# Embedding sums, pairwise field products and a three-layer network

A Trainium2 kernel in raw Bass, and a series of changes to it. Each change is traced through the code, then its result is given.

The kernel scores 2048 rows in four chunks of 512: it finds the embedding sum of each of 39 fields, forms all pairwise products of the sums, and feeds them with 16 dense inputs through three dense layers. Small tables are summed once on the vector engine, split into three bf16 parts, and looked up by one-hot matmuls followed by a masked pick; the other tables are fetched row by row with indirect DMAs, two of them moving to one-hot lookup after the first chunk. For each of six row blocks `k` the tensor queue's `select` fills the PSUM banks `pa` and `pb`, the scalar queue copies `pa` to `factor`, the vector queue's `multiply` writes `z`, the scalar queue rounds it to `z_hi`, and `remainder` writes `z_lo` for the first-layer matmuls. Each queue is a separate program; the tensor and vector queues handle the next chunk's lookups in the gaps of the current chunk's first layer. Ordering between queues comes from hand-placed semaphores, most of whose awaited values are computed from the chunk `c` and the block `k` or group `g`.

## The inputs

The reference program's inputs, by name, type and shape:

~~~text
dense_ctx: float32 [2048, 16]
ids: int32 [2048, 39]
tbl_0: float32 [125000, 64]
tbl_1: float32 [1000, 64]
tbl_2: float32 [1250, 64]
tbl_3: float32 [1000, 64]
tbl_4: float32 [125000, 64]
tbl_5: float32 [125000, 64]
tbl_6: float32 [1250, 64]
tbl_7: float32 [12500, 64]
tbl_8: float32 [12500, 64]
tbl_9: float32 [12500, 64]
tbl_10: float32 [1000, 64]
tbl_11: float32 [1250, 64]
tbl_12: float32 [1000, 64]
tbl_13: float32 [12500, 64]
tbl_14: float32 [12500, 64]
tbl_15: float32 [1250, 64]
tbl_16: float32 [1000, 64]
tbl_17: float32 [12500, 64]
tbl_18: float32 [1250, 64]
tbl_19: float32 [1000, 64]
tbl_20: float32 [1000, 64]
tbl_21: float32 [1000, 64]
tbl_22: float32 [1250, 64]
tbl_23: float32 [1000, 64]
tbl_24: float32 [1000, 64]
tbl_25: float32 [12500, 64]
tbl_26: float32 [1250, 64]
tbl_27: float32 [1000, 64]
tbl_28: float32 [1000, 64]
tbl_29: float32 [1000, 64]
tbl_30: float32 [1000, 64]
tbl_31: float32 [1000, 64]
tbl_32: float32 [1000, 64]
tbl_33: float32 [1000, 64]
tbl_34: float32 [1250, 64]
tbl_35: float32 [12500, 64]
tbl_36: float32 [1000, 64]
tbl_37: float32 [1000, 64]
tbl_38: float32 [1000, 64]
W_top1: float32 [757, 512]
b_top1: float32 [512]
W_top2: float32 [512, 256]
b_top2: float32 [256]
W_top3: float32 [256, 1]
~~~

## The kernel

This version passes the check below.

~~~python
from contextlib import ExitStack
import concourse.bass as bass
from concourse import mybir
ALU = mybir.AluOpType
ACT = mybir.ActivationFunctionType
AX = mybir.AxisListType
F32 = mybir.dt.float32
BF16 = mybir.dt.bfloat16
F32R = mybir.dt.float32r
I32 = mybir.dt.int32
FIRST = 0
P = 128
BATCH = 2048
CHUNK = 512
CHUNKS = BATCH // CHUNK
TILES = CHUNK // P
DIM = 64
FIELDS = 39
DENSE = 16
VOCAB = [125000, 1000, 1250, 1000, 125000, 125000, 1250, 12500, 12500, 12500, 1000, 1250, 1000, 12500, 12500,
         1250, 1000, 12500, 1250, 1000, 1000, 1000, 1250, 1000, 1000, 12500, 1250, 1000, 1000, 1000, 1000,
         1000, 1000, 1000, 1250, 12500, 1000, 1000, 1000]
SHELVES = 125
SPLIT = 112
W8, W10, WMID = 8, 10, 100
F8 = [f for f in range(FIELDS) if VOCAB[f] == SHELVES * W8]
F10 = [f for f in range(FIELDS) if VOCAB[f] == SHELVES * W10]
EARLY = F8 + F10
LARGE = [f for f in range(FIELDS) if VOCAB[f] > SHELVES * WMID]
MIDDLE = [f for f in range(FIELDS) if VOCAB[f] == SHELVES * WMID]
NMID = 2
LATE = LARGE + MIDDLE
ORDER = EARLY + LATE
NE, NL = len(EARLY), len(LATE)
NFETCH = NL - NMID
NHOT = NE + NMID
LANE = 32
PER_GROUP = P // LANE
GROUPS = NE // PER_GROUP
GROUP_W = [W8 if ORDER[g * PER_GROUP] in F8 else W10 for g in range(GROUPS)]
G8 = GROUP_W.count(W8)
BATCHES = [(0, 3), (3, G8), (G8, GROUPS)]
PARTS = 3
RE, RL = PARTS * NE, PARTS * NL
PIECE = 25
PIECES = WMID // PIECE
STAGES = 4
PAIRS = FIELDS * (FIELDS - 1) // 2
EARLY_PAIRS = NE * (NE - 1) // 2
KCH = 6
KROWS = [P, P, EARLY_PAIRS - 2 * P, P, P, PAIRS - EARLY_PAIRS + DENSE - 2 * P]
H1, H2 = 512, 256
M1, M2 = H1 // P, H2 // P
ROUND = 12582912.0
QR_ROWS = CHUNKS * NHOT
C_PART, C_J8, C_J10, C_INV, C_OFF, C_NEGW = range(6)
O_SUM = 0
O_E1 = O_SUM + GROUPS * RE
O_E2 = O_E1 + KCH * P
O_L1 = O_E2 + 3 * P
O_L2 = O_L1 + P
O_ID = O_L2 + 3 * P
O_SLOT = O_ID + P
NCONST = O_SLOT + WMID
MID_TILES = min(TILES, CHUNK // (NMID * WMID))
MID_STEPS = {1: [0], 2: [0, 2], 4: [0, 2, 4, 6]}[TILES // MID_TILES]
GROUP_STEPS = [7, 9, 11, 13, 15, 17, 19]
SUM_STEPS = GROUP_STEPS[1:] + [21]
ROW_STEPS = {2: 2, 3: 3}
NEXT_ROW_STEPS = {0: 15, 1: 23}
HOT_STEPS = {3: 10, 4: 12, 5: 14, 6: 16}
AHEAD = 3
PIECE_STEPS = [12, 15, 18, 20, 22]
ZRING = 3
def build_tower(nc, ids_rows, ids_cols, dense_t, tab8, tab10, late_tables, w1, w2, columns, fconst, bconst, out):
    assert EARLY_PAIRS <= 3 * P and sum(KROWS) == w1.shape[0] and QR_ROWS <= P
    with ExitStack() as ctx:
        def sb(name, shape, dt):
            return ctx.enter_context(nc.sbuf_tensor(name, shape, dt))
        def ps(name):
            return ctx.enter_context(nc.psum_tensor(name, [P, CHUNK], F32))
        def sem(name):
            return ctx.enter_context(nc.semaphore(name))
        shelf_dram = nc.dram_tensor("shelf_scratch", (CHUNKS, NHOT, CHUNK), BF16, kind="Internal").ap()
        slot_dram = nc.dram_tensor("slot_scratch", (CHUNKS, NHOT, CHUNK), BF16, kind="Internal").ap()
        fc = sb("fc", [P, 6], F32)
        bc = sb("bc", [P, NCONST], BF16)
        shelf_h = sb("shelf_h", [QR_ROWS, CHUNK], BF16)
        slot_h = sb("slot_h", [QR_ROWS, CHUNK], BF16)
        idc = sb("idc", [P, CHUNKS * TILES * NL], I32)
        idx = sb("idx", [P, TILES, NL], I32)
        mid_shelf = sb("mid_shelf", [P, CHUNKS * TILES, NMID], F32)
        mid_slot = sb("mid_slot", [P, CHUNKS * TILES * NMID], F32)
        stage = sb("stage", [P, STAGES, PER_GROUP * W10 * DIM], F32)
        tsum = sb("tsum", [P, NE, W10], F32)
        trest = sb("trest", [P, NE, W10], F32)
        tparts = sb("tparts", [P, NE, LANE], BF16)
        msum = sb("msum", [P, NMID, WMID], F32)
        mrest = sb("mrest", [P, NMID, WMID], F32)
        mparts = sb("mparts", [P, NMID, PARTS, WMID], BF16)
        shelf_b = sb("shelf_b", [P, NHOT, CHUNK], BF16)
        slot_b = sb("slot_b", [P, GROUPS, CHUNK], BF16)
        onehot = sb("onehot", [P, NHOT, CHUNK], BF16)
        picked = sb("picked", [P, GROUPS, CHUNK], BF16)
        mid_picked = sb("mid_picked", [P, MID_TILES * NMID, WMID], F32)
        rows = sb("rows", [P, TILES, NL, DIM], F32)
        rsum = sb("rsum", [P, TILES, NL], F32)
        rrest = sb("rrest", [P, 2, TILES, NL], F32)
        rparts = sb("rparts", [P, TILES, PARTS, NL], BF16)
        s_early = sb("s_early", [RE, CHUNK], BF16)
        s_late = sb("s_late", [RL, CHUNK], BF16)
        factor = sb("factor", [P, CHUNK], F32)
        z = sb("z", [P, CHUNK], F32)
        idr = factor[0:QR_ROWS, :].bitcast(I32)
        shelf_f = z[0:QR_ROWS, :]
        z_hi = sb("z_hi", [P, ZRING, CHUNK], F32R)
        z_lo = sb("z_lo", [P, ZRING, CHUNK], F32R)
        dense = sb("dense", [DENSE, CHUNK], F32)
        w1_hi = sb("w1_hi", [P, KCH, H1], F32R)
        w1_lo = sb("w1_lo", [P, KCH, H1], F32R)
        w2_sb = sb("w2_sb", [P, M1, H2], F32)
        cols = sb("cols", [P, 2 * M2 + M1], F32)
        w3_sb, b1_sb, b2_sb = cols[:, 0:M2], cols[:, M2:M2 + M1], cols[:, M2 + M1:]
        hidden = sb("hidden", [P, M1 + M2, CHUNK], F32)
        w1_raw = hidden
        h1, h2 = hidden[:, 0:M1, :], hidden[:, M1:, :]
        y_sb = sb("y_sb", [1, CHUNK], F32)
        look = ps("look")
        early = ps("early")
        pa = ps("pa")
        pb = ps("pb")
        ph = [ps(f"ph{m}") for m in range(M1)]
        FIRST_BANKS = [look, ph[3]]
        SPREAD_BANKS = ph[0:3]
        sum_w = bc[:, O_SUM:O_E1].rearrange("p (g s) -> p g s", g=GROUPS)
        ident = bc[:, O_ID:O_ID + P]
        slots = bc[:, O_SLOT:NCONST]
        ids_in = sem("ids_in")
        consts_in = sem("consts_in")
        bconst_in = sem("bconst_in")
        select_in = sem("select_in")
        idc_in = sem("idc_in")
        dense_in = sem("dense_in")
        w1_in = sem("w1_in")
        w2_in = sem("w2_in")
        w1_rounded = sem("w1_rounded")
        w1_split = sem("w1_split")
        stage_in = [sem(f"stage_in{i}") for i in range(STAGES)]
        stage_summed = sem("stage_summed")
        shelf_calc = sem("shelf_calc")
        shelf_spread = sem("shelf_spread")
        shelf_copied = sem("shelf_copied")
        shelf_ready = sem("shelf_ready")
        slot_ready = sem("slot_ready")
        mid_calc = sem("mid_calc")
        scratch_shelf = sem("scratch_shelf")
        scratch_slot = sem("scratch_slot")
        shelf_in = [sem(f"shelf_in{g}") for g in range(GROUPS + 1)]
        slot_in = [sem(f"slot_in{n}") for n in range(PER_GROUP)]
        zeroed = sem("zeroed")
        table_split = sem("table_split")
        tparts_ready = sem("tparts_ready")
        mid_split = sem("mid_split")
        mparts_ready = sem("mparts_ready")
        onehot_ready = sem("onehot_ready")
        mid_onehot_ready = sem("mid_onehot_ready")
        looked_up = sem("looked_up")
        picked_ready = sem("picked_ready")
        mid_looked_up = sem("mid_looked_up")
        mid_ready = sem("mid_ready")
        idx_ready = sem("idx_ready")
        rows_in = [sem(f"rows_in{t}") for t in range(TILES)]
        rows_summed = [sem(f"rows_summed{t}") for t in range(TILES)]
        row_split = sem("row_split")
        rparts_ready = sem("rparts_ready")
        early_acc = sem("early_acc")
        early_ready = sem("early_ready")
        late_acc = sem("late_acc")
        late_ready = sem("late_ready")
        selected = sem("selected")
        factor_ready = sem("factor_ready")
        z_product = sem("z_product")
        dense_placed = sem("dense_placed")
        z_hi_ready = sem("z_hi_ready")
        z_lo_ready = sem("z_lo_ready")
        h1_acc = sem("h1_acc")
        h1_ready = sem("h1_ready")
        h2_acc = sem("h2_acc")
        h2_ready = sem("h2_ready")
        y_acc = sem("y_acc")
        y_ready = sem("y_ready")
        y_out = sem("y_out")
        block = ctx.enter_context(nc.Block())
        @block.sync
        def _(sp):
            sp.dma_start(idr[:, :], ids_rows).then_inc(ids_in, 16)
            sp.dma_start(fc[:, :], fconst).then_inc(consts_in, 16)
            def to_stage(use, n, src):
                if use >= STAGES:
                    sp.wait_ge(stage_summed, use - STAGES + 1)
                for a, b in ((0, SPLIT), (SPLIT, SHELVES)):
                    sp.dma_start(stage[a:b, use % STAGES, 0:n], src[a:b, :]).then_inc(stage_in[use % STAGES], 16)
            def load_group(g):
                n = PER_GROUP * GROUP_W[g] * DIM
                to_stage(g, n, tab8[:, g * n:(g + 1) * n] if g < G8 else tab10[:, (g - G8) * n:(g - G8 + 1) * n])
            def load_shelves(c, first, last):
                for g in range(first, last):
                    a, b = g * PER_GROUP, min((g + 1) * PER_GROUP, NHOT)
                    sp.dma_start(shelf_b[:, a:b, :],
                                 shelf_dram[bass.ds(c, 1), a:b, :].rearrange("c f n -> c (f n)").partition_broadcast(P)
                                 ).then_inc(shelf_in[g], 16)
            def load_slots(c):
                for lane in range(PER_GROUP):
                    sp.dma_start(slot_b[lane * LANE:(lane + 1) * LANE, :, :],
                                 slot_dram[bass.ds(c, 1), 0:NE, :].rearrange("c (g l) n -> l c g n", l=PER_GROUP)[lane]
                                 .partition_broadcast(LANE)).then_inc(slot_in[lane], 16)
            load_group(0)
            load_group(1)
            sp.wait_ge(slot_ready, 1)
            sp.dma_start(slot_dram.rearrange("c f n -> (c f) n"), slot_h[:, :]).then_inc(scratch_slot, 16)
            load_group(2)
            sp.dma_start(bc[:, 0:O_ID], bconst[:, 0:O_ID]).then_inc(select_in, 16)
            sp.dma_start(shelf_dram.rearrange("c f n -> (c f) n"), shelf_h[:, :]).then_inc(scratch_shelf, 16)
            sp.wait_ge(scratch_slot, 16)
            load_slots(0)
            for g in range(3, GROUPS):
                load_group(g)
            a = 0
            for k in range(KCH):
                for r0, r1 in ((0, SPLIT), (SPLIT, KROWS[k])):
                    sp.dma_start(w1_raw[r0:r1, k, :], w1[a + r0:a + r1, :]).then_inc(w1_in, 16)
                a += KROWS[k]
            sp.dma_start(w2_sb[:, :, :], w2.rearrange("(k p) n -> p k n", p=P)).then_inc(w2_in, 16)
            sp.wait_ge(scratch_shelf, 16)
            sp.wait_ge(onehot_ready, GROUPS)
            load_shelves(1, 0, 3)
            sp.wait_ge(picked_ready, GROUPS)
            load_slots(1)
            sp.wait_ge(rows_in[TILES - 1], 16 * NL)
            load_shelves(1, 3, GROUPS + 1)
            for i in range(NMID):
                for q in range(PIECES):
                    src = late_tables[NFETCH + i].rearrange("(q r) d -> q (r d)", q=SHELVES)
                    to_stage(GROUPS + i * PIECES + q, PIECE * DIM, src[:, q * PIECE * DIM:(q + 1) * PIECE * DIM])
            with sp.Fori(2, CHUNKS) as c:
                sp.wait_ge(onehot_ready, c * GROUPS)
                load_shelves(c, 0, GROUPS)
                sp.wait_ge(mid_onehot_ready, c - 1)
                load_shelves(c, GROUPS, GROUPS + 1)
                sp.wait_ge(picked_ready, c * GROUPS)
                load_slots(c)
        @block.gpsimd
        def _(pool):
            pool.dma_start(idc[:, :], ids_cols).then_inc(idc_in, 16)
            pool.wait_ge(idc_in, 16)
            def fetch(c, t, fields):
                pool.tensor_copy(idx[:, t, 0:fields], idc[:, bass.ds((c * TILES + t) * NL, fields)]
                                 ).then_inc(idx_ready, 1)
                pool.wait_ge(idx_ready, c * TILES + t + 1)
                pool.nop(nofuse=True)
                for k in range(fields):
                    pool.indirect_dma_start(rows[:, t, k, :], None, late_tables[k],
                                            bass.IndirectOffsetOnAxis(ap=idx[:, t, k:k + 1], axis=0)
                                            ).then_inc(rows_in[t], 16)
            for t in range(TILES):
                fetch(0, t, NL)
            with pool.Fori(1, CHUNKS) as c:
                for t in range(TILES):
                    pool.wait_ge(rows_summed[t], c)
                    fetch(c, t, NFETCH)
        def rows_landed(c, first):
            return 16 * NL if first else 16 * NL + 16 * NFETCH * c
        @block.vector
        def _(dve):
            dve.wait_ge(ids_in, 16)
            dve.wait_ge(consts_in, 16)
            dve.tensor_scalar(shelf_f[:, :], idr[:, :], fc[0:QR_ROWS, C_INV:C_INV + 1],
                              fc[0:QR_ROWS, C_OFF:C_OFF + 1], ALU.mult, ALU.add).then_inc(shelf_calc, 1)
            dve.wait_ge(shelf_calc, 1)
            dve.tensor_scalar(shelf_h[:, :], shelf_f[:, :], ROUND, ROUND, ALU.add,
                              ALU.subtract).then_inc(shelf_ready, 1)
            dve.wait_ge(shelf_ready, 1)
            dve.scalar_tensor_tensor(out=slot_h[:, :], in0=shelf_h[:, :], scalar=fc[0:QR_ROWS, C_NEGW:C_NEGW + 1],
                                     in1=idr[:, :], op0=ALU.mult, op1=ALU.add).then_inc(slot_ready, 1)
            dve.memset(tparts[:, :, :], 0.0).then_inc(zeroed, 1)
            dve.wait_ge(idc_in, 16)
            mid_ids = idc[:, :].rearrange("p (t k) -> p t k", k=NL)[:, :, NFETCH:NL]
            dve.tensor_scalar(mid_shelf[:, :, :], mid_ids, 1.0 / WMID, 0.5 / WMID - 0.5, ALU.mult,
                              ALU.add).then_inc(mid_calc, 1)
            dve.wait_ge(mid_calc, 1)
            dve.tensor_scalar(mid_shelf[:, :, :], mid_shelf[:, :, :], ROUND, ROUND, ALU.add,
                              ALU.subtract).then_inc(mid_calc, 1)
            dve.wait_ge(mid_calc, 2)
            dve.scalar_tensor_tensor(out=mid_slot[:, :].rearrange("p (t k) -> p t k", k=NMID),
                                     in0=mid_shelf[:, :, :], scalar=-float(WMID), in1=mid_ids, op0=ALU.mult,
                                     op1=ALU.add).then_inc(mid_calc, 1)
            def split(value, rest, part, calc, base, done):
                dve.tensor_copy(part(0), value).then_inc(calc, 1)
                dve.wait_ge(calc, base + 1)
                dve.tensor_tensor(rest(0), value, part(0), ALU.subtract).then_inc(calc, 1)
                dve.wait_ge(calc, base + 2)
                dve.tensor_copy(part(1), rest(0)).then_inc(calc, 1)
                dve.wait_ge(calc, base + 3)
                dve.tensor_tensor(rest(1), rest(0), part(1), ALU.subtract).then_inc(calc, 1)
                dve.wait_ge(calc, base + 4)
                dve.tensor_copy(part(2), rest(1)).then_inc(done, 1)
            def sum_stage(use, n, o):
                dve.wait_ge(stage_in[use % STAGES], 32 * (use // STAGES + 1))
                dve.tensor_reduce(o, stage[0:SHELVES, use % STAGES, 0:n * DIM].rearrange("p (r d) -> p r d", d=DIM),
                                  AX.X, ALU.add).then_inc(stage_summed, 1)
            def onehots(c, g):
                a, b = g * PER_GROUP, min((g + 1) * PER_GROUP, NHOT)
                if c is FIRST:
                    dve.wait_ge(shelf_copied, b)
                else:
                    dve.wait_ge(shelf_in[g], 16 * c)
                dve.tensor_scalar(onehot[0:SHELVES, a:b, :], shelf_b[0:SHELVES, a:b, :],
                                  fc[0:SHELVES, C_PART:C_PART + 1], None, ALU.is_equal
                                  ).then_inc(onehot_ready if g < GROUPS else mid_onehot_ready, 1)
            def pick(c, g, bank):
                if g == 0:
                    for lane in range(PER_GROUP):
                        dve.wait_ge(slot_in[lane], 16 * (c + 1))
                dve.wait_ge(looked_up, c * GROUPS + g + 1)
                j = C_J8 if GROUP_W[g] == W8 else C_J10
                dve.scalar_tensor_tensor(out=picked[:, g, :], in0=slot_b[:, g, :], scalar=fc[:, j:j + 1],
                                         in1=bank[:, :], op0=ALU.is_equal, op1=ALU.mult).then_inc(picked_ready, 1)
            def pick_middle(c, r):
                dve.wait_ge(mid_looked_up, (c - 1) * (TILES // MID_TILES) + r + 1)
                if r == 0:
                    dve.wait_ge(mid_calc, 3)
                else:
                    dve.wait_ge(mid_ready, ((c - 1) * TILES + r * MID_TILES) * NMID)
                for n in range(MID_TILES):
                    t = r * MID_TILES + n
                    for i in range(NMID):
                        at = n * NMID + i
                        dve.scalar_tensor_tensor(out=mid_picked[:, at, :], in0=slots,
                                                 scalar=mid_slot[:, bass.ds((c * TILES + t) * NMID + i, 1)],
                                                 in1=look[:, at * WMID:(at + 1) * WMID], op0=ALU.is_equal,
                                                 op1=ALU.mult, accum_out=rsum[:, t, NFETCH + i:NFETCH + i + 1]
                                                 ).then_inc(mid_ready, 1)
            def sum_rows(c, t, first):
                n = NL if first else NFETCH
                dve.wait_ge(rows_in[t], rows_landed(c, first))
                dve.tensor_reduce(rsum[:, t, 0:n], rows[:, t, 0:n, :], AX.X, ALU.add).then_inc(rows_summed[t], 1)
            def split_rows(c, first):
                for t in range(TILES):
                    dve.wait_ge(rows_summed[t], c + 1)
                if not first:
                    dve.wait_ge(mid_ready, c * TILES * NMID)
                split(rsum[:, :, :], lambda i: rrest[:, i, :, :], lambda i: rparts[:, :, i, :], row_split, 4 * c,
                      rparts_ready)
            def multiply(c, k):
                if not (k == 0 and c is FIRST):
                    dve.wait_ge(z_lo_ready, c * KCH + k)
                dve.wait_ge(factor_ready, c * KCH + k + 1)
                dve.tensor_tensor(z[0:KROWS[k], :], factor[0:KROWS[k], :], pb[0:KROWS[k], :],
                                  ALU.mult).then_inc(z_product, 1)
            def remainder(c, k):
                dve.wait_ge(z_hi_ready, c * KCH + k + 1)
                dve.tensor_tensor(z_lo[0:KROWS[k], k % ZRING, :], z[0:KROWS[k], :],
                                  z_hi[0:KROWS[k], k % ZRING, :].bitcast(F32), ALU.subtract).then_inc(z_lo_ready, 1)
            def sum_group(g):
                w = GROUP_W[g]
                sum_stage(g, PER_GROUP * w, tsum[0:SHELVES, g * PER_GROUP:(g + 1) * PER_GROUP, 0:w])
            def split_groups(n):
                a, b = BATCHES[n]
                w = GROUP_W[a]
                dve.wait_ge(stage_summed, b)
                if n == 0:
                    dve.wait_ge(zeroed, 1)
                fa, fb = a * PER_GROUP, b * PER_GROUP
                split(tsum[0:SHELVES, fa:fb, 0:w], lambda i: (trest, tsum)[i][0:SHELVES, fa:fb, 0:w],
                      lambda i: tparts[0:SHELVES, fa:fb, i * w:(i + 1) * w], table_split, 4 * n, tparts_ready)
            for g in (0, 1, 2):
                sum_group(g)
                onehots(FIRST, g)
            split_groups(0)
            for g in (3, 4):
                onehots(FIRST, g)
            for g in (0, 1):
                pick(0, g, FIRST_BANKS[g % 2])
            sum_group(3)
            pick(0, 2, FIRST_BANKS[0])
            onehots(FIRST, 5)
            sum_group(4)
            split_groups(1)
            onehots(FIRST, 6)
            sum_group(5)
            for g in (3, 4):
                pick(0, g, FIRST_BANKS[g % 2])
            sum_group(6)
            split_groups(2)
            for g in (5, 6):
                pick(0, g, FIRST_BANKS[g % 2])
            def split_w1(k):
                dve.wait_ge(w1_rounded, k + 1)
                dve.tensor_tensor(w1_lo[0:KROWS[k], k, :], w1_raw[0:KROWS[k], k, :],
                                  w1_hi[0:KROWS[k], k, :].bitcast(F32), ALU.subtract).then_inc(w1_split, 1)
            split_w1(0)
            sum_rows(0, 0, True)
            multiply(FIRST, 0)
            split_w1(1)
            remainder(0, 0)
            sum_rows(0, 1, True)
            multiply(0, 1)
            split_w1(2)
            remainder(0, 1)
            def sum_middle(n):
                i, q = divmod(n, PIECES)
                sum_stage(GROUPS + n, PIECE, msum[0:SHELVES, i, q * PIECE:(q + 1) * PIECE])
                if q == PIECES - 1:
                    dve.wait_ge(stage_summed, GROUPS + n + 1)
                    split(msum[0:SHELVES, i, :], lambda n: (mrest, msum)[n][0:SHELVES, i, :],
                          lambda n: mparts[0:SHELVES, i, n, :], mid_split, 4 * i, mparts_ready)
            def step(c, first=False, last=False):
                if not first and not last:
                    for g in range(AHEAD):
                        onehots(c + 1, g)
                for k in range(KCH):
                    if first and k >= 1 and k + 2 < KCH:
                        split_w1(k + 2)
                    for m in range(M1):
                        at = k * M1 + m
                        if not last:
                            if at == 4 and first:
                                onehots(c + 1, 0)
                            if at in GROUP_STEPS:
                                g = GROUP_STEPS.index(at)
                                if g + 1 < GROUPS and first:
                                    onehots(c + 1, g + 1)
                                pick(c + 1, g, look)
                            for g in HOT_STEPS:
                                if at == HOT_STEPS[g] and not first:
                                    onehots(c + 1, g)
                            if at == 22:
                                onehots(c + 1, GROUPS)
                        if m == {1: 1}.get(k, 1) and 0 < k < KCH - 1:
                            remainder(c, k + 1)
                        for t in ROW_STEPS:
                            if at == ROW_STEPS[t]:
                                sum_rows(c, t, first)
                        for t in NEXT_ROW_STEPS:
                            if at == NEXT_ROW_STEPS[t] and not last:
                                sum_rows(c + 1, t, False)
                        if at in MID_STEPS and not first:
                            pick_middle(c, MID_STEPS.index(at))
                        if at == 3:
                            split_rows(c, first)
                        if first and at in PIECE_STEPS:
                            sum_middle(PIECE_STEPS.index(at))
                    if k < 4:
                        multiply(c, k + 2)
                if not last:
                    pieces = list(range(len(PIECE_STEPS), NMID * PIECES)) if first else []
                    multiply(c + 1, 0)
                    for n in pieces[0:1]:
                        sum_middle(n)
                    remainder(c + 1, 0)
                    multiply(c + 1, 1)
                    for n in pieces[1:2]:
                        sum_middle(n)
                    remainder(c + 1, 1)
                    for n in pieces[2:]:
                        sum_middle(n)
            step(0, first=True)
            with dve.Fori(1, CHUNKS - 1) as c:
                step(c)
            step(CHUNKS - 1, last=True)
        @block.scalar
        def _(act):
            act.dma_start(bc[:, O_ID:], bconst[:, O_ID:]).then_inc(bconst_in, 16)
            act.dma_start(dense[:, :], dense_t[:, 0:CHUNK]).then_inc(dense_in, 16)
            act.dma_start(cols[:, :], columns).then_inc(w2_in, 16)
            for f in range(NE):
                act.wait_ge(shelf_spread, f + 1)
                act.copy(shelf_b[:, f, :], SPREAD_BANKS[f % 3][:, :]).then_inc(shelf_copied, 1)
            act.wait_ge(w1_in, 16 * 2 * KCH)
            for k in range(KCH):
                act.copy(w1_hi[0:KROWS[k], k, :], w1_raw[0:KROWS[k], k, :]).then_inc(w1_rounded, 1)
            def round_z(c, k, last=False):
                act.wait_ge(selected, c * KCH + k + 1)
                act.copy(factor[0:KROWS[k], :], pa[0:KROWS[k], :]).then_inc(factor_ready, 1)
                act.wait_ge(z_product, c * KCH + k + 1)
                if k == KCH - 1:
                    act.wait_ge(dense_in, 16 * (c + 1))
                    act.copy(z[0:DENSE, :], dense[:, :]).then_inc(dense_placed, 1)
                    act.wait_ge(dense_placed, c + 1)
                    if not last:
                        act.dma_start(dense[:, :], dense_t[:, bass.ds((c + 1) * CHUNK, CHUNK)]).then_inc(dense_in, 16)
                act.copy(z_hi[0:KROWS[k], k % ZRING, :], z[0:KROWS[k], :]).then_inc(z_hi_ready, 1)
            act.wait_ge(early_acc, 1)
            act.copy(s_early[:, :], early[0:RE, :]).then_inc(early_ready, 1)
            act.wait_ge(w2_in, 32)
            round_z(0, 0)
            round_z(0, 1)
            def step(c, first=False, last=False):
                for k in range(KCH):
                    if k == 1:
                        act.wait_ge(late_acc, c + 1)
                        act.copy(s_late[:, :], look[0:RL, :]).then_inc(late_ready, 1)
                    if k < 4:
                        round_z(c, k + 2, last)
                for m in range(M1):
                    if m == M2 and not last:
                        act.wait_ge(early_acc, c + 2)
                        act.copy(s_early[:, :], early[0:RE, :]).then_inc(early_ready, 1)
                    act.wait_ge(h1_acc, c * M1 + m + 1)
                    act.activation(h1[:, m, :], ph[m][:, :], ACT.Relu, bias=b1_sb[:, m:m + 1]).then_inc(h1_ready, 1)
                if not last:
                    round_z(c + 1, 0)
                    round_z(c + 1, 1)
                for m in range(M2):
                    act.wait_ge(h2_acc, c * M2 + m + 1)
                    act.activation(h2[:, m, :], ph[m][:, :], ACT.Relu, bias=b2_sb[:, m:m + 1]).then_inc(h2_ready, 1)
                act.wait_ge(y_acc, c + 1)
                if not first:
                    act.wait_ge(y_out, 16 * c)
                act.copy(y_sb[:, :], ph[2][0:1, :]).then_inc(y_ready, 1)
                act.wait_ge(y_ready, c + 1)
                act.dma_start(out[:, bass.ds(c * CHUNK, CHUNK)], y_sb[:, :]).then_inc(y_out, 16)
            step(0, first=True)
            with act.Fori(1, CHUNKS - 1) as c:
                step(c)
            step(CHUNKS - 1, last=True)
            act.wait_ge(y_out, 16 * CHUNKS)
        @block.tensor
        def _(pe):
            pe.wait_ge(bconst_in, 16)
            def lookup(c, g, bank):
                pe.wait_ge(onehot_ready, c * GROUPS + g + 1)
                for lane in range(PER_GROUP):
                    f = g * PER_GROUP + lane
                    mm = pe.matmul(bank[lane * LANE:(lane + 1) * LANE, :], tparts[0:SHELVES, f, :],
                                   onehot[0:SHELVES, f, :], start=True, stop=True)
                mm.then_inc(looked_up, 1)
            def sum_lanes(c, g):
                pe.wait_ge(picked_ready, c * GROUPS + g + 1)
                mm = pe.matmul(early[0:RE, :], sum_w[:, g, :], picked[:, g, :], start=(g == 0),
                               stop=(g == GROUPS - 1))
                if g == GROUPS - 1:
                    mm.then_inc(early_acc, 1)
            def lookup_middle(c, r):
                if r == 0:
                    pe.wait_ge(mid_onehot_ready, c)
                    pe.wait_ge(mparts_ready, NMID)
                else:
                    pe.wait_ge(mid_ready, ((c - 1) * TILES + r * MID_TILES) * NMID)
                for n in range(MID_TILES):
                    t = r * MID_TILES + n
                    for i in range(NMID):
                        a = (n * NMID + i) * WMID
                        for part in range(PARTS):
                            mm = pe.matmul(look[:, a:a + WMID], onehot[0:SHELVES, NE + i, t * P:(t + 1) * P],
                                           mparts[0:SHELVES, i, part, :], start=(part == 0), stop=(part == PARTS - 1))
                mm.then_inc(mid_looked_up, 1)
            def transpose_late(c, first):
                pe.wait_ge(rparts_ready, c + 1)
                if not first:
                    pe.wait_ge(mid_ready, c * TILES * NMID)
                for t in range(TILES):
                    mm = pe.matmul(look[0:RL, t * P:(t + 1) * P], rparts[:, t, :, :].rearrange("p a f -> p (a f)"),
                                   ident, start=True, stop=True)
                mm.then_inc(late_acc, 1)
            def select(c, k):
                n = KROWS[k]
                def pick_rows(bank, o_early=None, o_late=None):
                    if o_early is not None:
                        mm = pe.matmul(bank[0:n, :], bc[0:RE, o_early:o_early + n], s_early[:, :],
                                       start=True, stop=o_late is None)
                    if o_late is not None:
                        mm = pe.matmul(bank[0:n, :], bc[0:RL, o_late:o_late + n], s_late[:, :],
                                       start=o_early is None, stop=True)
                    return mm
                if k == 0:
                    pe.wait_ge(early_ready, c + 1)
                if k == 3:
                    pe.wait_ge(late_ready, c + 1)
                if not (k == 0 and c is FIRST):
                    pe.wait_ge(z_product, c * KCH + k)
                pick_rows(pa, O_E1 + k * P, O_L1 if k == 5 else None)
                if k < 3:
                    pick_rows(pb, O_E2 + k * P).then_inc(selected, 1)
                else:
                    pick_rows(pb, None, O_L2 + (k - 3) * P).then_inc(selected, 1)
            pe.wait_ge(shelf_ready, 1)
            for f in range(NE):
                if f >= 3:
                    pe.wait_ge(shelf_copied, f - 2)
                pe.matmul(SPREAD_BANKS[f % 3][:, :], ident[0:QR_ROWS, f:f + 1].to_broadcast([QR_ROWS, P]),
                          shelf_h[:, :], start=True, stop=True).then_inc(shelf_spread, 1)
            pe.wait_ge(select_in, 16)
            for a, b in BATCHES:
                for g in range(a, b):
                    pe.wait_ge(tparts_ready, BATCHES.index((a, b)) + 1)
                    if g >= 2:
                        pe.wait_ge(picked_ready, g - 1)
                    lookup(0, g, FIRST_BANKS[g % 2])
                    if g > 0:
                        sum_lanes(0, g - 1)
            sum_lanes(0, GROUPS - 1)
            select(FIRST, 0)
            select(0, 1)
            pe.wait_ge(w2_in, 32)
            def step(c, first=False, last=False):
                for k in range(KCH):
                    pe.wait_ge(z_hi_ready, c * KCH + k + 1)
                    if first:
                        pe.wait_ge(w1_split, k + 1)
                    n = KROWS[k]
                    for m in range(M1):
                        if k == 0 and m == 2 and not first:
                            pe.wait_ge(y_ready, c)
                        hi, lo = w1_hi[0:n, k, m * P:(m + 1) * P], w1_lo[0:n, k, m * P:(m + 1) * P]
                        pe.matmul(ph[m][:, :], hi, z_hi[0:n, k % ZRING, :], start=(k == 0), stop=False)
                        pe.matmul(ph[m][:, :], lo, z_hi[0:n, k % ZRING, :], start=False, stop=False)
                        if m == 0:
                            pe.wait_ge(z_lo_ready, c * KCH + k + 1)
                        mm = pe.matmul(ph[m][:, :], hi, z_lo[0:n, k % ZRING, :], start=False, stop=(k == KCH - 1))
                        if k == KCH - 1:
                            mm.then_inc(h1_acc, 1)
                        at = k * M1 + m
                        if not last and at in GROUP_STEPS:
                            g = GROUP_STEPS.index(at)
                            if g > 0:
                                pe.wait_ge(picked_ready, (c + 1) * GROUPS + g)
                            else:
                                pe.wait_ge(late_ready, c + 1)
                            lookup(c + 1, g, look)
                        if not last and at in SUM_STEPS:
                            sum_lanes(c + 1, SUM_STEPS.index(at))
                        if not first and at in MID_STEPS:
                            lookup_middle(c, MID_STEPS.index(at))
                        if at == 5:
                            transpose_late(c, first)
                    if k < 4:
                        select(c, k + 2)
                if not last:
                    select(c + 1, 0)
                for k in range(M1):
                    pe.wait_ge(h1_ready, c * M1 + max(k + 1, M2))
                    for m in range(M2):
                        mm = pe.matmul(ph[m][:, :], w2_sb[:, k, m * P:(m + 1) * P], h1[:, k, :],
                                       start=(k == 0), stop=(k == M1 - 1))
                        if k == M1 - 1:
                            mm.then_inc(h2_acc, 1)
                    if k == 1 and not last:
                        select(c + 1, 1)
                for m in range(M2):
                    pe.wait_ge(h2_ready, c * M2 + m + 1)
                    mm = pe.matmul(ph[2][0:1, :], w3_sb[:, m:m + 1], h2[:, m, :], start=(m == 0),
                                   stop=(m == M2 - 1))
                mm.then_inc(y_acc, 1)
            step(0, first=True)
            with pe.Fori(1, CHUNKS - 1) as c:
                step(c)
            step(CHUNKS - 1, last=True)
def _pairs():
    early = [(a, b) for a in range(NE) for b in range(a + 1, NE)]
    late = [(a, b) for a in range(NE) for b in range(NE, FIELDS)]
    late += [(a, b) for a in range(NE, FIELDS) for b in range(a + 1, FIELDS)]
    late[2 * P:2 * P] = [None] * DENSE
    return [early[0:P], early[P:2 * P], early[2 * P:], late[0:P], late[P:2 * P], late[2 * P:]]
def _w1_rows(np):
    index = {pair: n for n, pair in enumerate(zip(*(x.tolist() for x in np.triu_indices(FIELDS, k=1))))}
    rows, dense = [], PAIRS
    for chunk in _pairs():
        for pair in chunk:
            if pair is None:
                rows.append(dense)
                dense += 1
            else:
                rows.append(index[tuple(sorted((ORDER[pair[0]], ORDER[pair[1]])))])
    return np.array(rows)
def _shape_constants(np):
    fconst = np.zeros((P, 6), np.float32)
    p = np.arange(P)
    fconst[:, C_PART] = p
    for col, w in ((C_J8, W8), (C_J10, W10)):
        r = p % LANE
        fconst[:, col] = np.where(r < PARTS * w, r % w, -1)
    for row in range(QR_ROWS):
        f = row % NHOT
        w = VOCAB[ORDER[f]] // SHELVES if f < NE else WMID
        fconst[row, C_INV] = 1.0 / w
        fconst[row, C_OFF] = 0.5 / w - 0.5
        fconst[row, C_NEGW] = -w
    bconst = np.zeros((P, NCONST), np.float32)
    for g in range(GROUPS):
        w = GROUP_W[g]
        for lane in range(PER_GROUP):
            for i in range(PARTS):
                a = lane * LANE + i * w
                bconst[a:a + w, O_SUM + g * RE + i * NE + g * PER_GROUP + lane] = 1
    for k, chunk in enumerate(_pairs()):
        for r, pair in enumerate(chunk):
            for place, o_early, o_late in zip(pair or (), (O_E1 + k * P, O_E2 + k * P), (O_L1, O_L2 + (k - 3) * P)):
                for i in range(PARTS):
                    if place < NE:
                        bconst[i * NE + place, o_early + r] = 1
                    else:
                        bconst[i * NL + place - NE, o_late + r] = 1
    bconst[p, O_ID + p] = 1
    bconst[:, O_SLOT:] = np.arange(WMID)
    return fconst, bconst
def kernel(**inputs):
    import numpy as np
    import concourse.bacc as bacc
    from concourse.bass_utils import run_bass_kernel_spmd
    nc = bacc.Bacc("TRN2", target_bir_lowering=False, num_devices=1)
    arrays = {}
    def dram(name, a):
        a = np.ascontiguousarray(a)
        arrays[name] = a
        return nc.dram_tensor(name, a.shape, mybir.dt.from_np(a.dtype), kind="ExternalInput").ap()
    ids = np.asarray(inputs["ids"])
    hot = np.array(EARLY + LATE[NFETCH:])
    by_field = ids.T[hot].reshape(NHOT, CHUNKS, CHUNK).transpose(1, 0, 2).reshape(QR_ROWS, CHUNK)
    by_row = ids[:, np.array(LATE)].reshape(BATCH // P, P, NL).transpose(1, 0, 2).reshape(P, -1)
    def shelves(fields):
        return np.concatenate([np.asarray(inputs[f"tbl_{f}"]).reshape(SHELVES, -1) for f in fields], axis=1)
    columns = np.concatenate([np.asarray(inputs[n]).reshape(-1, P).T for n in ("W_top3", "b_top1", "b_top2")], axis=1)
    fconst, bconst = _shape_constants(np)
    out = nc.dram_tensor("out", (1, BATCH), F32, kind="ExternalOutput").ap()
    build_tower(
        nc, dram("ids_rows", by_field), dram("ids_cols", by_row), dram("dense_t", np.asarray(inputs["dense_ctx"]).T),
        dram("tab8", shelves(F8)), dram("tab10", shelves(F10)), [dram(f"tab_{f}", inputs[f"tbl_{f}"]) for f in LATE],
        dram("w1", np.asarray(inputs["W_top1"])[_w1_rows(np)]), dram("w2", inputs["W_top2"]),
        dram("columns", columns), dram("fconst", fconst), dram("bconst", bconst.astype(np.dtype("bfloat16"))), out)
    r = run_bass_kernel_spmd(nc, [arrays], core_ids=[0])
    return r.results[0]["out"].reshape(BATCH, 1)
~~~

## The check

Each version is built for the chip and then run in the instruction-level simulator with its race detector on. The run must end, and the outputs must be finite and agree with the reference within bounds. A version can fail by a data race (a PSUM bank conflict among them), a semaphore race, a deadlock, NaN or inf, wrong values, a read of memory that it has not written, or a refusal by the build. The simulator fills memory that was never written with NaN and refuses most reads of bytes that still belong to an earlier tile.

## Change 1, to the kernel above

~~~diff
--- before.py
+++ after.py
@@ -415,9 +415,17 @@
                     split(msum[0:SHELVES, i, :], lambda n: (mrest, msum)[n][0:SHELVES, i, :],
                           lambda n: mparts[0:SHELVES, i, n, :], mid_split, 4 * i, mparts_ready)
             def step(c, first=False, last=False):
-                if not first and not last:
-                    for g in range(AHEAD):
-                        onehots(c + 1, g)
+                if not first:
+                    multiply(c, 0)
+                    if not last:
+                        onehots(c + 1, 0)
+                    remainder(c, 0)
+                    multiply(c, 1)
+                    if not last:
+                        onehots(c + 1, 1)
+                    remainder(c, 1)
+                    if not last:
+                        onehots(c + 1, 2)
                 for k in range(KCH):
                     if first and k >= 1 and k + 2 < KCH:
                         split_w1(k + 2)
~~~

The change has every vector step after the first begin with `multiply` and `remainder` for its own chunks `k` = 0 and 1, interleaved, in all but the last step, with `onehots` for groups 0 to 2. Two things are to be checked: whether `z_product` and `z_lo_ready` rise exactly `KCH` times per batch chunk, and whether `onehots(c + 1, g)` overwrites `onehot` only after `lookup` for chunk `c` has read it.

Vector step 0 still closes with `multiply(c + 1, 0)`, `remainder(c + 1, 0)`, `multiply(c + 1, 1)` and `remainder(c + 1, 1)`, and step 1 now opens with the same four calls for the same chunk. With the four pairs of its `k` loop, `z_product` and `z_lo_ready` rise 8 times for chunk 1, against `KCH` = 6.

Groups 0 to 2 of `onehots(c + 1, g)` are written once, at the head. By then the preceding step's `pick` calls have waited for `looked_up` up to `c * GROUPS + 7`, so every `lookup` of chunk `c` has read `onehot`. That place holds.

The repeated `multiply(1, 0)` waits for `z_lo_ready` 6 and `factor_ready` 7, both passed, and overwrites `z`. The repeated `remainder(1, 0)` waits for `z_hi_ready` 7, but the first pairs already took it to 8, so the wait says nothing about the second write. The Trainium skill's VectorE page states that the drain does not make a same-engine read-after-write safe. `z` is read unordered, and `factor` no longer holds block 0 either.

Verdict: it fails with a data race.

Result: the version failed with a data race.

~~~text
RaceCondition: Single-core race (core 0)
READ(z) without proper synchronization with prior op WRITE(z) which is DVE instruction #110, but this READ is only synchronized with DVE instructions through #108.
Prior Instruction I-766 : DVE TensorTensor wait:S[factor_ready]>=R[DVE_tmp_763] out=[dt.float32@z_set:[[512, 128], [1, 512]]] in=[dt.float32@factor_set:[[512, 128], [1, 512]], dt.float32@pb_set:[[512, 128], [1, 512]]] op=AluOpType.mult  update:S[z_product]++1
Current Instruction I-774 : DVE TensorTensor wait:S[z_hi_ready]>=R[DVE_tmp_763] out=[dt.float32r@z_lo_set:[[1536, 128], [1, 512]]] in=[dt.float32@z_set:[[512, 128], [1, 512]], dt.float32@z_hi_set:[[1536, 128], [1, 512]]] op=AluOpType.subtract  update:S[z_lo_ready]++1
~~~

## Change 2, to the kernel above

~~~diff
--- before.py
+++ after.py
@@ -219,7 +219,7 @@
             sp.wait_ge(slot_ready, 1)
             sp.dma_start(slot_dram.rearrange("c f n -> (c f) n"), slot_h[:, :]).then_inc(scratch_slot, 16)
             load_group(2)
-            sp.dma_start(bc[:, 0:O_ID], bconst[:, 0:O_ID]).then_inc(select_in, 16)
+            sp.dma_start(bc[:, 0:O_ID], bconst[:, 0:O_ID]).then_inc(bconst_in, 16)
             sp.dma_start(shelf_dram.rearrange("c f n -> (c f) n"), shelf_h[:, :]).then_inc(scratch_shelf, 16)
             sp.wait_ge(scratch_slot, 16)
             load_slots(0)
~~~

The change makes the sync queue's load of `bc[:, 0:O_ID]` increment `bconst_in` in place of `select_in`. Two things are to be checked: whether the tensor queue's `pe.wait_ge(bconst_in, 16)` guarantees that the `ident` columns of `bc` have landed, and whether `pe.wait_ge(select_in, 16)` has an increment that satisfies it.

The scalar queue's first instruction loads `bc[:, O_ID:]`, which holds `ident`, and adds 16 to `bconst_in`. The sync queue's load of `bc[:, 0:O_ID]` now adds 16 to the same semaphore. It follows `sp.wait_ge(slot_ready, 1)`, which needs only `ids_in`, `consts_in` and three vector instructions, so nothing places it after the scalar load or after the tensor queue's wait. The Trainium skill's DMA page says that DMAs from SP and ACT interleave on the same 16 engines, and that two in flight on one semaphore can fill each other's count. A value of 16 may therefore come from the wrong load, and the spread matmuls could read `ident` before it lands.

`select_in` loses its only increment, so `pe.wait_ge(select_in, 16)` can never pass. That is a second fault, a stall. The first is met earlier: the wait on `bconst_in` opens the tensor queue, the wait on `select_in` follows 28 spread matmuls, and the sync load depends on nothing behind it. The ambiguous wait is a semaphore race.

Verdict: it fails with a semaphore race.

Result: the version failed with a semaphore race.

~~~text
SemaphoreRace: SP (I-62) increments semaphore 102:bconst_in from 16 to 32 and is not ordered after PE (I-1305)'s wait for it >= 16, which can be met by Activation (I-1034) (incremented it to 16) and also by this update: on hardware the wait may pass after either.
~~~

## Change 3, to the kernel above

~~~diff
--- before.py
+++ after.py
@@ -415,9 +415,19 @@
                     split(msum[0:SHELVES, i, :], lambda n: (mrest, msum)[n][0:SHELVES, i, :],
                           lambda n: mparts[0:SHELVES, i, n, :], mid_split, 4 * i, mparts_ready)
             def step(c, first=False, last=False):
-                if not first and not last:
-                    for g in range(AHEAD):
+                if not first:
+                    for g in range(0, 0 if last else 3):
                         onehots(c + 1, g)
+                    multiply(c, 0)
+                    for g in range(3, 3 if last else 4):
+                        onehots(c + 1, g)
+                    remainder(c, 0)
+                    for g in range(4, 4 if last else 6):
+                        onehots(c + 1, g)
+                    multiply(c, 1)
+                    for g in range(6, 6 if last else 7):
+                        onehots(c + 1, g)
+                    remainder(c, 1)
                 for k in range(KCH):
                     if first and k >= 1 and k + 2 < KCH:
                         split_w1(k + 2)
~~~

The change has each vector step after the first open with `multiply` and `remainder` for `k` = 0 and 1, in all but the last step with `onehots(c + 1, g)` for all seven groups spread before and between them. Two things are to be checked: whether `onehot_ready` rises exactly `GROUPS` times per batch chunk, and whether `z_product` and `z_lo_ready` rise exactly `KCH` times per batch chunk.

The head of a middle step issues `onehots(c + 1, g)` for 3 + 1 + 2 + 1 groups, which is all seven. The `HOT_STEPS` loop is still in place and repeats groups 3 to 6 at `at` = 10, 12, 14 and 16. `onehot_ready` rises 11 times in such a step against `GROUPS` = 7. This is a fault.

Step 0 still ends with both `multiply`/`remainder` pairs for chunk 1, and the head of step 1 issues them again. With blocks 2 to 5 that makes 8 increments of `z_product` and of `z_lo_ready`, against `KCH` = 6.

The second fault is met first, since it lies ahead of `at` = 10. After step 0, `z_lo_ready` and `z_hi_ready` stand at 8. The repeated `multiply(1, 0)` needs 6 of the former, passes and writes `z` anew. The repeated `remainder(1, 0)` needs `z_hi_ready` 7, a count earned by the earlier product. No semaphore connects the new write of `z` to this read, which is a data race.

Verdict: it fails with a data race.

Result: the version failed with a data race.

~~~text
RaceCondition: Single-core race (core 0)
READ(z) without proper synchronization with prior op WRITE(z) which is DVE instruction #113, but this READ is only synchronized with DVE instructions through #108.
Prior Instruction I-776 : DVE TensorTensor wait:S[factor_ready]>=R[DVE_tmp_773] out=[dt.float32@z_set:[[512, 128], [1, 512]]] in=[dt.float32@factor_set:[[512, 128], [1, 512]], dt.float32@pb_set:[[512, 128], [1, 512]]] op=AluOpType.mult  update:S[z_product]++1
Current Instruction I-780 : DVE TensorTensor wait:S[z_hi_ready]>=R[DVE_tmp_773] out=[dt.float32r@z_lo_set:[[1536, 128], [1, 512]]] in=[dt.float32@z_set:[[512, 128], [1, 512]], dt.float32@z_hi_set:[[1536, 128], [1, 512]]] op=AluOpType.subtract  update:S[z_lo_ready]++1
~~~

## Change 4, to the kernel above

~~~diff
--- before.py
+++ after.py
@@ -68,8 +68,6 @@
 SUM_STEPS = GROUP_STEPS[1:] + [21]
 ROW_STEPS = {2: 2, 3: 3}
 NEXT_ROW_STEPS = {0: 15, 1: 23}
-HOT_STEPS = {3: 10, 4: 12, 5: 14, 6: 16}
-AHEAD = 3
 PIECE_STEPS = [12, 15, 18, 20, 22]
 ZRING = 3
 def build_tower(nc, ids_rows, ids_cols, dense_t, tab8, tab10, late_tables, w1, w2, columns, fconst, bconst, out):
@@ -138,7 +136,6 @@
         ids_in = sem("ids_in")
         consts_in = sem("consts_in")
         bconst_in = sem("bconst_in")
-        select_in = sem("select_in")
         idc_in = sem("idc_in")
         dense_in = sem("dense_in")
         w1_in = sem("w1_in")
@@ -219,7 +216,6 @@
             sp.wait_ge(slot_ready, 1)
             sp.dma_start(slot_dram.rearrange("c f n -> (c f) n"), slot_h[:, :]).then_inc(scratch_slot, 16)
             load_group(2)
-            sp.dma_start(bc[:, 0:O_ID], bconst[:, 0:O_ID]).then_inc(select_in, 16)
             sp.dma_start(shelf_dram.rearrange("c f n -> (c f) n"), shelf_h[:, :]).then_inc(scratch_shelf, 16)
             sp.wait_ge(scratch_slot, 16)
             load_slots(0)
@@ -361,38 +357,25 @@
                 dve.wait_ge(z_hi_ready, c * KCH + k + 1)
                 dve.tensor_tensor(z_lo[0:KROWS[k], k % ZRING, :], z[0:KROWS[k], :],
                                   z_hi[0:KROWS[k], k % ZRING, :].bitcast(F32), ALU.subtract).then_inc(z_lo_ready, 1)
-            def sum_group(g):
-                w = GROUP_W[g]
-                sum_stage(g, PER_GROUP * w, tsum[0:SHELVES, g * PER_GROUP:(g + 1) * PER_GROUP, 0:w])
-            def split_groups(n):
-                a, b = BATCHES[n]
+            for n, (a, b) in enumerate(BATCHES):
                 w = GROUP_W[a]
+                for g in range(a, b):
+                    sum_stage(g, PER_GROUP * w, tsum[0:SHELVES, g * PER_GROUP:(g + 1) * PER_GROUP, 0:w])
+                    if n == 0:
+                        onehots(FIRST, g)
+                    if g == a and n == 1:
+                        for later in range(b - 2, GROUPS):
+                            onehots(FIRST, later)
+                    if g == a and n > 0:
+                        for done in range(*BATCHES[n - 1]):
+                            pick(0, done, FIRST_BANKS[done % 2])
                 dve.wait_ge(stage_summed, b)
                 if n == 0:
                     dve.wait_ge(zeroed, 1)
                 fa, fb = a * PER_GROUP, b * PER_GROUP
                 split(tsum[0:SHELVES, fa:fb, 0:w], lambda i: (trest, tsum)[i][0:SHELVES, fa:fb, 0:w],
                       lambda i: tparts[0:SHELVES, fa:fb, i * w:(i + 1) * w], table_split, 4 * n, tparts_ready)
-            for g in (0, 1, 2):
-                sum_group(g)
-                onehots(FIRST, g)
-            split_groups(0)
-            for g in (3, 4):
-                onehots(FIRST, g)
-            for g in (0, 1):
-                pick(0, g, FIRST_BANKS[g % 2])
-            sum_group(3)
-            pick(0, 2, FIRST_BANKS[0])
-            onehots(FIRST, 5)
-            sum_group(4)
-            split_groups(1)
-            onehots(FIRST, 6)
-            sum_group(5)
-            for g in (3, 4):
-                pick(0, g, FIRST_BANKS[g % 2])
-            sum_group(6)
-            split_groups(2)
-            for g in (5, 6):
+            for g in range(*BATCHES[-1]):
                 pick(0, g, FIRST_BANKS[g % 2])
             def split_w1(k):
                 dve.wait_ge(w1_rounded, k + 1)
@@ -415,9 +398,19 @@
                     split(msum[0:SHELVES, i, :], lambda n: (mrest, msum)[n][0:SHELVES, i, :],
                           lambda n: mparts[0:SHELVES, i, n, :], mid_split, 4 * i, mparts_ready)
             def step(c, first=False, last=False):
-                if not first and not last:
-                    for g in range(AHEAD):
+                if not first:
+                    for g in range(0, 0 if last else 3):
                         onehots(c + 1, g)
+                    multiply(c, 0)
+                    for g in range(3, 3 if last else 4):
+                        onehots(c + 1, g)
+                    remainder(c, 0)
+                    for g in range(4, 4 if last else 6):
+                        onehots(c + 1, g)
+                    multiply(c, 1)
+                    for g in range(6, 6 if last else 7):
+                        onehots(c + 1, g)
+                    remainder(c, 1)
                 for k in range(KCH):
                     if first and k >= 1 and k + 2 < KCH:
                         split_w1(k + 2)
@@ -431,10 +424,7 @@
                                 if g + 1 < GROUPS and first:
                                     onehots(c + 1, g + 1)
                                 pick(c + 1, g, look)
-                            for g in HOT_STEPS:
-                                if at == HOT_STEPS[g] and not first:
-                                    onehots(c + 1, g)
-                            if at == 22:
+                            if at == 18:
                                 onehots(c + 1, GROUPS)
                         if m == {1: 1}.get(k, 1) and 0 < k < KCH - 1:
                             remainder(c, k + 1)
@@ -452,25 +442,15 @@
                             sum_middle(PIECE_STEPS.index(at))
                     if k < 4:
                         multiply(c, k + 2)
-                if not last:
-                    pieces = list(range(len(PIECE_STEPS), NMID * PIECES)) if first else []
-                    multiply(c + 1, 0)
-                    for n in pieces[0:1]:
-                        sum_middle(n)
-                    remainder(c + 1, 0)
-                    multiply(c + 1, 1)
-                    for n in pieces[1:2]:
-                        sum_middle(n)
-                    remainder(c + 1, 1)
-                    for n in pieces[2:]:
-                        sum_middle(n)
+                for n in range(len(PIECE_STEPS), NMID * PIECES if first else 0):
+                    sum_middle(n)
             step(0, first=True)
             with dve.Fori(1, CHUNKS - 1) as c:
                 step(c)
             step(CHUNKS - 1, last=True)
         @block.scalar
         def _(act):
-            act.dma_start(bc[:, O_ID:], bconst[:, O_ID:]).then_inc(bconst_in, 16)
+            act.dma_start(bc[:, :], bconst).then_inc(bconst_in, 16)
             act.dma_start(dense[:, :], dense_t[:, 0:CHUNK]).then_inc(dense_in, 16)
             act.dma_start(cols[:, :], columns).then_inc(w2_in, 16)
             for f in range(NE):
@@ -590,7 +570,6 @@
                     pe.wait_ge(shelf_copied, f - 2)
                 pe.matmul(SPREAD_BANKS[f % 3][:, :], ident[0:QR_ROWS, f:f + 1].to_broadcast([QR_ROWS, P]),
                           shelf_h[:, :], start=True, stop=True).then_inc(shelf_spread, 1)
-            pe.wait_ge(select_in, 16)
             for a, b in BATCHES:
                 for g in range(a, b):
                     pe.wait_ge(tparts_ready, BATCHES.index((a, b)) + 1)
~~~

The change loads `bc` in one DMA, reorders the first chunk's picks, and moves later chunks' `onehots` and first two `multiply`/`remainder` pairs to the step's start. Two things are to be checked: whether `select(c + 1, 1)` waits on a `z_product` that the vector queue can reach, and whether `onehots(c + 1, g)` overwrites `onehot` only after `lookup` for chunk `c` has read it.

`select(c + 1, 1)` waits for `z_product` `(c + 1) * KCH + 1`, the increment of `multiply(c + 1, 0)`, which now opens vector step `c + 1` behind three `onehots`, or none in the last step. To get there the vector queue finishes step `c`, whose tensor-fed waits are met by the first-layer loop and earlier selects, all ahead of that `select`. The `onehots` need `shelf_in`, loaded once `onehot_ready` is `(c + 2) * GROUPS`, which step `c` supplies. The `factor` copy needs `select(c + 1, 0)`, issued earlier. The pairs left the step's end, so each chunk counts 6.

In every step after 0, all seven `onehots(c + 1, g)` follow step `c - 1`, where `pick` awaited `looked_up` for every group of chunk `c`. The group written at `at == 18` follows `pick_middle` at 0 and 2, which awaited `mid_looked_up`. Both overwrites come after the reads.

In the first chunk, picks 0 to 2 follow the first split, and `lookup(0, 2, ...)` needs no pick beyond `picked_ready` 1; picks 3 and 4 follow the second split, 5 and 6 the third. The single `bc` load is awaited in full by the tensor queue's first instruction.

Verdict: it passes the check.

Result: the version passed the check.

## Change 5, on top of change 4

~~~diff
--- before.py
+++ after.py
@@ -442,8 +442,18 @@
                             sum_middle(PIECE_STEPS.index(at))
                     if k < 4:
                         multiply(c, k + 2)
-                for n in range(len(PIECE_STEPS), NMID * PIECES if first else 0):
-                    sum_middle(n)
+                if not last:
+                    pieces = list(range(len(PIECE_STEPS), NMID * PIECES)) if first else []
+                    multiply(c + 1, 0)
+                    for n in pieces[0:1]:
+                        sum_middle(n)
+                    remainder(c + 1, 0)
+                    multiply(c + 1, 1)
+                    for n in pieces[1:2]:
+                        sum_middle(n)
+                    remainder(c + 1, 1)
+                    for n in pieces[2:]:
+                        sum_middle(n)
             step(0, first=True)
             with dve.Fori(1, CHUNKS - 1) as c:
                 step(c)
~~~

The change ends each vector step but the last with `multiply` and `remainder` for the next chunk's `k` = 0 and 1, placing the remaining `sum_middle` calls among them. Two things are to be checked: whether each `sum_middle` piece is still summed once and in order, and whether `z_product` and `z_lo_ready` rise exactly `KCH` times per batch chunk.

`PIECE_STEPS` has five entries, so step 0 sums pieces 0 to 4 inside its loop. At its end `pieces` is 5, 6, 7, and the slices `pieces[0:1]`, `pieces[1:2]` and `pieces[2:]` issue each once in that order. Pieces 3 and 7 end a table and start its `split`. In later steps the list is empty. That place holds.

The version it starts from already opens every step after the first with `multiply(c, 0)`, `remainder(c, 0)`, `multiply(c, 1)` and `remainder(c, 1)`. The new lines issue the same four calls at the end of the step before. With blocks 2 to 5, `z_product` and `z_lo_ready` rise 8 times for chunk 1 against `KCH` = 6.

When step 1 opens, `z_lo_ready` and `z_hi_ready` are at 8. Its `multiply(1, 0)` awaits `z_lo_ready` 6 and `factor_ready` 7, passes, and writes `z` again. Its `remainder(1, 0)` awaits `z_hi_ready` 7, which was reached from the earlier product. No semaphore orders this read of `z` after the new write, so it is a data race.

Verdict: it fails with a data race.

Result: the version failed with a data race.

~~~text
RaceCondition: Single-core race (core 0)
READ(z) without proper synchronization with prior op WRITE(z) which is DVE instruction #113, but this READ is only synchronized with DVE instructions through #108.
Prior Instruction I-775 : DVE TensorTensor wait:S[factor_ready]>=R[DVE_tmp_772] out=[dt.float32@z_set:[[512, 128], [1, 512]]] in=[dt.float32@factor_set:[[512, 128], [1, 512]], dt.float32@pb_set:[[512, 128], [1, 512]]] op=AluOpType.mult  update:S[z_product]++1
Current Instruction I-779 : DVE TensorTensor wait:S[z_hi_ready]>=R[DVE_tmp_772] out=[dt.float32r@z_lo_set:[[1536, 128], [1, 512]]] in=[dt.float32@z_set:[[512, 128], [1, 512]], dt.float32@z_hi_set:[[1536, 128], [1, 512]]] op=AluOpType.subtract  update:S[z_lo_ready]++1
~~~
